# A change to a kernel

A Trainium2 kernel in raw Bass. Each change is traced through the code before it is run; then its result is given, and at the end why.

## The inputs

From the reference program:

~~~python
kernel_name = 'mk_pixart_resid_d4_seqx_r8_c10e00'
~~~

The reference program's inputs, by name, type and shape:

~~~text
x: float32 [64, 64, 128]
ctx_1024: float32 [64, 64, 128]
condB_tau: float32 [64]
fside_BxS2_0: float32 [64, 64]
condB_pt: float32 [64]
_lenS2: int32 [64]
L0_xcond_Wq: float32 [128, 128]
L0_xcond_bq: float32 [128]
L0_xcond_Wk: float32 [128, 128]
L0_xcond_bk: float32 [128]
L0_xcond_Wv: float32 [128, 128]
L0_xcond_bv: float32 [128]
L0_xcond_Wo: float32 [128, 128]
L0_xcond_bo: float32 [128]
L0_ffn_g_info: float32 [12, 2, 128]
L0_ffn_W_qkv: float32 [128, 384]
L0_ffn_W_proj: float32 [128, 128]
L0_ffn_b_proj: float32 [128]
L1_xcond_Wq: float32 [128, 128]
L1_xcond_bq: float32 [128]
L1_xcond_Wk: float32 [128, 128]
L1_xcond_bk: float32 [128]
L1_xcond_Wv: float32 [128, 128]
L1_xcond_bv: float32 [128]
L1_xcond_Wo: float32 [128, 128]
L1_xcond_bo: float32 [128]
L1_ffn_Wg: float32 [128, 8]
L1_ffn_We: float32 [128, 128]
L1_ffn_be: float32 [128]
L2_xcond_W_a: float32 [128, 128]
L2_xcond_W_c: float32 [128, 256]
L2_ffn_gate_w: float32 [128, 8]
L2_ffn_sh_gate: float32 [128, 256]
L2_ffn_sh_up: float32 [128, 256]
L2_ffn_sh_down: float32 [256, 128]
L2_ffn_rt_gate: float32 [8, 128, 256]
L2_ffn_rt_up: float32 [8, 128, 256]
L2_ffn_rt_down: float32 [8, 256, 128]
L3_xcond_Wq: float32 [128, 128]
L3_xcond_bq: float32 [128]
L3_xcond_Wk: float32 [128, 128]
L3_xcond_bk: float32 [128]
L3_xcond_Wv: float32 [128, 128]
L3_xcond_bv: float32 [128]
L3_xcond_Wo: float32 [128, 128]
L3_xcond_bo: float32 [128]
L3_ffn_Wr: float32 [8, 128]
L3_ffn_br: float32 [8]
L3_ffn_W1: float32 [8, 512, 128]
L3_ffn_b1: float32 [8, 512]
L3_ffn_W2: float32 [8, 128, 512]
L3_ffn_b2: float32 [8, 128]
~~~

## The kernel

This version passes the check below. Parts that the changes do not touch are left out, as marked.

~~~python
from contextlib import ExitStack
import numpy as np
import concourse.bass as bass
from concourse import mybir
from concourse.alu_op_type import AluOpType as ALU
ACT = mybir.ActivationFunctionType
AX = mybir.AxisListType
F32 = mybir.dt.float32
BF16 = mybir.dt.bfloat16
I32 = mybir.dt.int32
U32 = mybir.dt.uint32
B, S, D = 64, 64, 128
H, E = 16, 8
G = H // 2
TOK = B * S
TILES = TOK // 128
CHUNK = 512
CHUNKS = TOK // CHUNK
TPC = CHUNK // 128
# ... lines 20 to 22 left out
NE = 8
# ... lines 24 to 26 left out
SLOTS = -(-(TOK // 128 + 8 - 1) // 4) * 4
TWO_ONES = float(np.array([0x3F803F80], np.uint32).view(np.float32)[0])
UNIT = 4
UNITS = B // UNIT
# ... lines 31 to 69 left out
def wait_reuse(eng, semaphore, value):
    if not isinstance(value, int) or value > 0:
        eng.wait_ge(semaphore, value)
def pipeline(eng, count, period, lag, step):
    first = -(-max(lag + 1, period) // period)
# ... lines 75 to 87 left out
def build(nc, a, out):
    ctx = ExitStack()
    with ctx:
        def sb(name, shape, dt=F32):
            return ctx.enter_context(nc.sbuf_tensor(name, shape, dt))
        def pb(name, banks):
# ... lines 94 to 104 stand in the diff
        xd = [xd_all[:, i] for i in range(2)]
# ... lines 106 to 108 left out
        ident = const("ident")
# ... lines 110 to 124 left out
        row_no = const("row_no")
        spare_row = const("spare_row")
# ... lines 127 to 136 left out
        stats = sb("stats", [128, TILES, 6])
# ... lines 138 to 144 stand in the diff
        tau_s = sb("tau_s", [128, B])
        dl = sb("dl", [64, 3, 64])
        dlb = sb("dlb", [64, 3, 64], BF16)
        delta_r = sb("delta_r", [128, TOK // 2], BF16)
# ... lines 149 to 165 left out
        kbd = [P_t[:, CHUNK * i:CHUNK * i + CHUNK] for i in range(2)]
# ... lines 167 to 173 stand in the diff
        n2 = [kbd[0], kbd[1], Pt[0], Pt[1], Pr[0]]
        sq = [P_t[:, CHUNK * c:CHUNK * c + CHUNK] for c in range(4)] + [work[1][:, CHUNK * c:CHUNK * c + CHUNK] for c in range(4)]
        simr = th[0][0:CHUNKS, :]
        gate = sb("gate", [128, 4, TILES])
        guide_pad = gate[:, :, :].rearrange("p j t -> p (j t)")[:, 0:3 * H]
        ones128 = sb("ones128", [128, 128])
        w1f = sb("w1f", [128, NE + D])
        be = sb("be", [128, D])
        Yt = QT[:, 0:TOK]
# ... lines 183 to 193 left out
        rw = sb("rw", [128, 2, NE])
        rb = sb("rb", [128, NE])
# ... lines 196 to 200 left out
        slot_e = sb("slot_e", [128, SLOTS], I32)
        slot_row = sb("slot_row", [128, SLOTS], I32)
        skip = sb("skip", [128, NE])
        wv = VB[:, :, :, :, :].rearrange("p b g i d -> p (b g i d)")
# ... lines 205 to 212 stand in the diff
        IN_COLS = [512, 512 + TPC]
        w_tile = [KT[:, IN_COLS[1] * i:IN_COLS[1] * i + IN_COLS[1]] for i in range(2)]
# ... lines 215 to 220 stand in the diff
        psT = pb("psT", 1)
        psY = pb("psY", 1)
        pair_and_o = [ctxT[:, 512 * i:512 * i + 512] for i in range(2)]
        logit3, oh3, *rt3 = [ctxT[:, 1024 + 256 * i:1280 + 256 * i] for i in range(6)]
        last_xT = [ctxT[:, 2560 + 512 * i:3072 + 512 * i] for i in range(3)]
        psS = [ps_sc[:, 512 * i:512 * i + 512] for i in range(2)]
        psP = [ps_sc[:, 1024 + 512 * i:1536 + 512 * i] for i in range(2)]
        psO = [ps_pt[:, 512 * i:512 * i + 512] for i in range(2)]
# ... lines 229 to 272 left out
        ots_ready = sem("ots_ready")
# ... lines 274 to 280 stand in the diff
        logit_ready = sem("logit_ready")
# ... lines 282 to 307 left out
        th_ready = sem("th_ready")
        mw_loaded = sem("mw_loaded")
# ... lines 310 to 312 left out
        group_step = sem("group_step")
# ... lines 314 to 322 left out
        chain_step = sem("chain_step")
# ... lines 324 to 331 stand in the diff
        logits_kept = sem("logits_kept")
        experts_loaded = sem("experts_loaded")
        tile_loaded = [sem(f"tile_loaded{i}") for i in range(4)]
        rows_out = [sem(f"rows_out{i}") for i in range(2)]
        rows_back = [sem(f"rows_back{i}") for i in range(4)]
        numbered = sem("numbered")
        row_nos = sem("row_nos")
# ... lines 339 to 344 left out
        sh_added = sem("sh_added")
        e_turned = sem("e_turned")
# ... lines 347 to 350 left out
        e_scaled = sem("e_scaled")
        e_weights = sem("e_weights")
        e_out = sem("e_out")
        e_y = sem("e_y")
        b2_loaded = sem("b2_loaded")
        ones_again = sem("ones_again")
# ... lines 357 to 363 stand in the diff
        def flat_part(m, j, q):
            first, n = GROUP_TILES[m][q]
            return ROUTE[m][j][:, NE * first:NE * (first + n)]
        def part(m, j, q):
# ... lines 368 to 375 stand in the diff
        sim_step = sem("sim_step")
# ... lines 377 to 401 left out
        SHARED_LN = [2, 3, 4, 5, 6]
        FULL = TOK // 128 + NE - 1
        MOE = [(5, 256, FULL, 0), (7, 512, FULL, FULL)]
# ... lines 405 to 407 left out
        def loads(m, k):
            return 16 * (m * of_slot[k % 4] + k // 4 + 1)
# ... lines 410 to 417 left out
        def _(sp):
# ... lines 419 to 477 left out
            def mixture(m):
# ... lines 479 to 494 left out
                else:
# ... lines 496 to 500 left out
                    for e in range(NE):
                        at = NE * n + 512 * e
# ... lines 503 to 512 left out
                for k in range(tiles):
                    if k >= 4:
                        sp.reg_load(rows[k % 4], slot_row[0:1, k:k + 1])
                    at = sp.snap(rows[k % 4], min_val=0, max_val=XS_ROWS - 128)
                    if k >= 4:
                        sp.wait_ge(e_xT, before + k - 3)
# ... lines 519 to 535 stand in the diff
            pool.memset(slots[:, :, :], 0.0).then_inc(zero_ready, 1)
# ... lines 537 to 546 left out
            def attention(l):
                wb = units_before[l]
                pool.wait_ge(w_loaded, W_DMAS * 16)
                def stage(u):
# ... lines 551 to 553 left out
                    for h in range(2):
                        at = (u * UNIT + 2 * h) * S
# ... lines 556 to 568 left out
                add_bias(1)
# ... lines 570 to 577 stand in the diff
                pauses += 1
# ... lines 579 to 593 stand in the diff
                    if t % 4 == 3 and t < (28 if m == 0 else 16):
                        pause()
                    if m == 1 and t == TILES - 3:
                        pool.memset(mark[:, :], 0.0).then_inc(nearly_out, 1)
            pool.tensor_copy(ident8[:, :], ident[0:CHUNKS, 0:CHUNKS]).then_inc(consts_ready, 1)
# ... lines 599 to 637 left out
            def mixture(m):
                ln, F, tiles, before = MOE[m]
# ... lines 640 to 646 stand in the diff
                for k in range(tiles):
                    i, j = k // 4 % 2, k % 4
# ... lines 649 to 656 stand in the diff
            for i in range(2):
                rows = slice(64 * i, 64 * i + 64)
# ... lines 659 to 666 left out
        def _(v):
# ... lines 668 to 703 left out
            def tile_stats(ln, t):
                if ln == 0:
                    v.wait_ge(x_loaded, 64)
                else:
                    v.wait_ge(x_updated, TILES * (ln - 1) + t + 1)
                v.bn_stats(stats[:, bass.ds(t, 1), :].rearrange("p o c -> p (o c)"),
                           X[:, bass.ds(t, 1), :].rearrange("p o d -> p (o d)")).then_inc(stats_ready, 1)
            def norms_of(ts, i):
                nonlocal n_ln
                n = n_ln
                v.wait_ge(stats_ready, TILES * 6 + ts.stop)
                variance(ts, ln_step, n)
                n_ln = n + CHAIN_STEPS
                def finish():
                    v.wait_ge(rsqrt_ready, 7 + i)
                    inverse_root(ts, ln_step, n + 5, root_inverted, 7 + i, norm_ready, 2 * (6 + i) + 1)
                return finish
# ... lines 721 to 728 left out
            def variance(ts, counter, n):
                me, mo, se, so = stats[:, ts, 1], stats[:, ts, 4], stats[:, ts, 2], stats[:, ts, 5]
                v.tensor_tensor(lnw[:, 0, ts], me, mo, ALU.add).then_inc(counter, 1)
                v.tensor_tensor(lnw[:, 1, ts], me, mo, ALU.subtract).then_inc(counter, 1)
                v.scalar_tensor_tensor(lnw[:, 2, ts], se, EPS * D, so, ALU.add, ALU.add).then_inc(counter, 1)
                v.wait_ge(counter, n + 2)
                v.scalar_tensor_tensor(lnw[:, 1, ts], lnw[:, 1, ts], 0.25, lnw[:, 1, ts], ALU.mult, ALU.mult).then_inc(counter, 1)
                v.wait_ge(counter, n + 4)
                v.scalar_tensor_tensor(lnw[:, 3, ts], lnw[:, 2, ts], 1.0 / D, lnw[:, 1, ts], ALU.mult, ALU.add).then_inc(counter, 1)
            def inverse_root(ts, counter, n, inverted, i, done, j):
# ... lines 739 to 745 stand in the diff
                v.scalar_tensor_tensor(t, t, -0.5, lnw[:, 3, ts], ALU.mult, ALU.mult).then_inc(counter, 1)
                v.wait_ge(counter, n + 2)
                v.scalar_tensor_tensor(rstd[:, ts], t, 1.5, y, ALU.add, ALU.mult).then_inc(done, 1)
                v.wait_ge(done, j)
                v.scalar_tensor_tensor(nmr[:, ts], lnw[:, 0, ts], -0.5, rstd[:, ts], ALU.mult, ALU.mult).then_inc(done, 1)
# ... lines 751 to 793 left out
            def attention(l):
                wb = units_before[l]
                masked = l == 1
                def scores(u):
# ... lines 798 to 809 left out
                    for t in range(2):
                        g = slice(HPR * t, HPR * t + HPR)
                        v.wait_ge(max_ready, 2 * n + t + 1)
                        v.tensor_tensor(pr[:, t], sc[:, :, g], mx4[:, :, g].unsqueeze(3).broadcast_to([128, RG, HPR, S]),
                                        ALU.subtract).then_inc(shifted, 1)
                def values(u):
# ... lines 816 to 830 stand in the diff
                    v.scalar_tensor_tensor(of_reg, of_reg, 0.5, reg_out[:, UNIT * u:UNIT * u + UNIT, :],
                                           ALU.mult, ALU.add).then_inc(ots_mixed, 1)
                def update(u):
# ... lines 834 to 838 left out
                    v.tensor_tensor(xt, psY[:, 0:256].rearrange("p (t d) -> p t d", d=D), xt, ALU.add).then_inc(x_updated, 2)
# ... lines 840 to 846 left out
                for u in range(UNITS + 3):
# ... lines 848 to 866 left out
                    if l == 3 and u in RANK_AT:
                        place(1, RANK_AT[u])
                    behind = 2 if l == 3 else 3
                    if behind <= u < UNITS + behind:
                        for t in (2 * (u - behind), 2 * (u - behind) + 1):
# ... lines 872 to 911 stand in the diff
                v.tensor_tensor_scan(flat_part(m, 4, q), not_first_of[size], flat_part(m, 1, q), 0.0, ALU.mult, ALU.add).then_inc(group_scan, 1)
            def rank_of(m, q, ps):
                v.wait_ge(group_rank, GROUPS * m + q + 1)
                v.tensor_tensor(part(m, 5, q), ps.rearrange("p (e t) -> p e t", e=NE), part(m, 1, q), ALU.mult).then_inc(group_step, 1)
            def place(m, q):
                n = GROUP_STEPS * (GROUPS * m + q)
                first, size = GROUP_TILES[m][q]
                ts = slice(first, first + size)
                v.wait_ge(group_step, n + 6)
                v.tensor_reduce(gate[:, 1, ts], part(m, 5, q).rearrange("p e t -> p t e"), AX.X, ALU.add).then_inc(group_step, 1)
# ... lines 922 to 940 stand in the diff
# ... lines 941 to 944 left out
                for k in range(2 * GROUPS + 2):
# ... lines 946 to 950 left out
                    elif q >= 0:
                        rank_of(0, q, psO[1][:, 64:128])
                        v.wait_ge(score_act, q + 1)
                        ts = slice(8 * q, 8 * q + 8)
# ... lines 955 to 962 left out
            def shared_hidden(c):
                for j in range(2):
# ... lines 965 to 967 left out
# ... lines 968 to 975 stand in the diff
                v.wait_ge(sim_step, 3)
                v.wait_ge(sim_pe, 3)
                v.tensor_scalar(n2[0][:, :], psS[0][:, :], n2g[:, 0:1], None, ALU.mult).then_inc(sim_act, 1)
# ... lines 979 to 1093 left out
            def mixture1():
# ... lines 1095 to 1113 left out
                v.scalar_tensor_tensor(rt[:, 1, :, :], rt[:, 3, :, :], float(CAP), oh[:, :, :], ALU.is_le, ALU.mult).then_inc(keep_step, 1)
                v.wait_ge(keep_step, 3)
                v.tensor_reduce(gate[:, 1, :], rt[:, 1, :, :].rearrange("p e t -> p t e"), AX.X, ALU.add).then_inc(keep_step, 1)
                v.wait_ge(keep_step, 4)
                v.tensor_tensor(gate[:, 1, :], gate[:, 1, :], gate[:, 3, :], ALU.mult).then_inc(keep_step, 1)
                v.wait_ge(keep_step, 5)
                v.wait_ge(y_kept, 2 * CHUNKS)
# ... lines 1121 to 1128 stand in the diff
                pipeline(v, CHUNKS, 2, 1, update)
            def attention2():
                norms(4)
                def step(k, turn, u, live):
                    s, r = u, (u + 1) % 2
                    if live(2):
                        v.wait_ge(s2_ready, k - 1)
                        wait_reuse(v, e2_ready, TPC * (k - 3))
                        v.tensor_reduce(nmx[s][:, :], psW[s][:, :].rearrange("p (t l) -> p t l", l=128), AX.X, ALU.max,
                                        negate=True).then_inc(nmx_ready, 1)
                    if live(0):
# ... lines 1140 to 1147 stand in the diff
                    if live(1):
# ... lines 1149 to 1159 left out
            def mixture(m):
                ln, F, tiles, before = MOE[m]
# ... lines 1162 to 1201 left out
                expert = lambda i: v.snap(experts[i], min_val=0, max_val=NE - 1)
# ... lines 1203 to 1206 left out
                else:
# ... lines 1208 to 1215 stand in the diff
                            wait_reuse(v, e_hidden, before + k - 1)
# ... lines 1217 to 1234 stand in the diff
                        v.tensor_copy(xT[s], (psT, psY)[s][:, 0:128]).then_inc(e_xT, 1)
                    if m == 0 and live(1):
                        r = (s + 1) % 2
                        v.wait_ge(e_act, before + k)
# ... lines 1239 to 1258 stand in the diff
            attention2()
# ... lines 1260 to 1264 left out
        def _(act):
# ... lines 1266 to 1311 left out
            def attention(l):
# ... lines 1313 to 1323 left out
                def take_pair_and_outputs(p, u):
                    n = wb + u
                    act.wait_ge(o_turned, n + 1)
                    act.wait_ge(pair_turned, p + 1)
                    act.wait_ge(y_ready, n)
                    wait_reuse(act, pair_logits, p - 1)
                    act.activation(pair_and_o[p % 2], psY[:, :], ACT.Copy).then_inc(o_evac, 1)
                def four_roots(j):
                    ts = slice(4 * j, 4 * j + 4)
                    act.wait_ge(chain_step, CHAIN_STEPS * j + 5)
# ... lines 1334 to 1344 stand in the diff
                    for c in range(4):
                        act.wait_ge(p_turned, 4 * n + c + 1)
                        act.activation(P_t[:, 512 * c:512 * c + 512], ps_pt[:, 512 * (c % 2):512 * (c % 2) + 512],
                                       ACT.Copy).then_inc(p_evac, 1)
# ... lines 1349 to 1352 left out
                for u in range(UNITS + 2):
                    if l == 3 and u >= PAIR_AT:
                        take_pair_and_outputs(u - PAIR_AT, u - 2)
                    elif u >= 2:
                        take_outputs(u - 2)
                    if 1 <= u <= UNITS:
# ... lines 1359 to 1373 stand in the diff
                act.activation(n2[1][:, :], n2[0][:, :], ACT.Sqrt).then_inc(sim_act, 1)
# ... lines 1375 to 1533 left out
        def _(pe):
            pe.wait_ge(w0_loaded, 32)
            as_bf16 = cst[:, 0:256].bitcast(BF16)
            def keep_clock(bank, n):
                for _ in range(n):
                    pe.matmul(bank, as_bf16[:, 0:128], as_bf16, start=True, stop=True)
# ... lines 1540 to 1578 left out
            def attention(l):
# ... lines 1580 to 1645 left out
                def project(u):
# ... lines 1647 to 1650 left out
                    p = u + 2 - PAIR_AT
                    o_cols = pair_and_o[p % 2][:, 256:512] if l == 3 and p >= 0 else ots[:, :]
                    for t in range(2):
                        mm = pe.matmul(psY[:, 128 * t:128 * t + 128], o_cols[:, 128 * t:128 * t + 128], w[:, 3, :],
# ... lines 1655 to 1668 stand in the diff
                    mm.then_inc(pair_logits, 1)
                for u in range(UNITS + 2):
                    if u < UNITS:
# ... lines 1672 to 1702 left out
                elif l == 0:
                    keep_clock(psS[0], 18)
                elif l == 2:
                    pe.wait_ge(l2_loaded, 80)
                    keep_clock(psS[0], 4)
# ... lines 1708 to 1737 stand in the diff
            def rank(m, q, at):
                n = GROUP_TILES[m][q][1]
                if m == 0:
                    wait_reuse(pe, placed, q - 1)
                    pe.wait_ge(logit_ready, q + 1)
# ... lines 1743 to 1749 stand in the diff
                    pe.matmul(at.rearrange("p (e t) -> p e t", e=NE), ones128[:, :], so_far(m, p).broadcast_to([128, NE, n]),
                              start=False, stop=False)
                pe.wait_ge(group_scan, GROUPS * m + q + 1)
                pe.matmul(at, below, flat_part(m, 1, q), start=False, stop=False)
                pe.matmul(at, ones128[:, :], flat_part(m, 4, q), start=False, stop=True).then_inc(group_rank, 1)
# ... lines 1755 to 1838 left out
            def mixture(m):
                ln, F, tiles, before = MOE[m]
# ... lines 1841 to 1846 stand in the diff
                    for j in range(TPC):
                        mm = pe.transpose((psT, psY)[k % 2][:, 128 * j:128 * j + 128], rows_of_x[0][:, TPC * k + j, 0:D], ident)
                    mm.then_inc(xt_in_psum, 1)
                def logits(c):
                    pe.wait_ge(xt_ready, CHUNKS * ln + c + 1)
                    if c % 2 == 0 and c > 0:
                        pe.wait_ge(logit_ready, c // 2)
                        pe.wait_ge(group_step, GROUP_STEPS * (c // 2 - 1) + 6)
                    for j in range(TPC):
                        at = 32 * (c % 2) + NE * j
# ... lines 1857 to 1866 left out
                def shared_down(c):
                    pe.wait_ge(sh_hid, 2 * c + 2)
                    wait_reuse(pe, sh_added, c)
                    for t in range(TPC):
                        for j in range(2):
                            at = (NE + 1) * 512 + 128 * j
# ... lines 1873 to 1875 left out
                if m == 0:
                    for k in range(2 * GROUPS + 2):
# ... lines 1878 to 1882 left out
                        if 1 <= k <= CHUNKS:
# ... lines 1884 to 1889 stand in the diff
                            shared_down(q)
                    pe.wait_ge(placed, GROUPS)
                    count(0, psO[1][:, 128:128 + NE])
# ... lines 1893 to 1903 left out
                if m == 0:
                    pe.wait_ge(sh_added, CHUNKS)
# ... lines 1906 to 1908 left out
                experts = [pe.alloc_register(f"expert{m}{i}") for i in range(4)]
                expert_in = lambda i: pe.snap(experts[i], min_val=0, max_val=NE - 1)
# ... lines 1911 to 1922 stand in the diff
                        pe.wait_ge(e_xT, before + k)
                        pe.wait_ge(e_weights, before + k)
                        wait_reuse(pe, e_h, before + k - 2)
# ... lines 1926 to 2079 left out
~~~

## The check

Each version is built for the chip and then run in the instruction-level simulator with its race detector on. The run must end, and the outputs must be finite and agree with the reference within bounds. A version can fail by a data race, a semaphore race, a deadlock, NaN or inf, wrong values, a read of memory that it has not written, or a refusal by the build. The simulator fills memory that was never written with NaN and refuses most reads of bytes that still belong to an earlier tile. The race detector takes semaphore waits and drains, with what follows from them, as order. Queue order serves between TensorE's matmuls and transposes, except in the row-tile case below; on another engine it does not order a compute instruction's write after an earlier compute instruction's read, whatever the distance. It also counts as data races, when nothing orders them, two engines on one PSUM bank and 32-partition quadrant, reads included; two matmuls from different row tiles of one tiling mode into one bank and quadrant; and two Pool instructions in which different Q7 cores both read or both write the same 16 partitions, the cores being counted from each operand's start partition. A wait on an engine's compute instruction covers its earlier compute instructions. Most reads of SBUF or PSUM bytes last written under another tensor's name are refused, padding included.

## Change 1, to the kernel above

~~~diff
--- before.py
+++ after.py
@@ -94,11 +94,14 @@
             return ctx.enter_context(nc.psum_tensor(name, [128, 512 * banks], F32))
         def sem(name):
             return ctx.enter_context(nc.semaphore(name))
-        X = sb("X", [128, TILES, D])
+        x_rows = sb("x_rows", [128, TILES, D + 3])
+        X = x_rows[:, :, 0:D]
+        row_rstd, row_nmr = x_rows[:, :, D + 1], x_rows[:, :, D + 2]
         ctxT = sb("ctxT", [128, TOK])
         QT = sb("QT", [128, TILES * (D + 2)])
-        ROW = [D + 2, D + 1]
-        rows_of_x = [QT[:, 0:TILES * w].rearrange("p (t d) -> p t d", d=w) for w in ROW]
+        ROW = [D + 2, D + 3]
+        rows_of_x = [QT[:, 0:TILES * ROW[0]].rearrange("p (t d) -> p t d", d=ROW[0]), x_rows]
+        NOWHERE = 2 * TOK
         KT = sb("KT", [128, TOK])
         VB = sb("VB", [128, B, G, 2, E + 1])
         xd_all = sb("xd", [128, 2, BPC, 2, S])
@@ -138,7 +141,7 @@
         lnw = sb("lnw", [128, 6, TILES])
         rstd = sb("rstd", [128, TILES])
         nmr = sb("nmr", [128, TILES])
-        work = [sb("work0", [128, 4 * CHUNK]), sb("work1", [128, 2 * CHUNK + 2 * TPC * (D + 2)])]
+        work = [sb("work0", [128, 4 * CHUNK]), sb("work1", [128, 2 * CHUNK + 2 * TPC * (D + 3)])]
         xn = [work[0][:, CHUNK * i:CHUNK * i + CHUNK].rearrange("p (t d) -> p t d", d=D) for i in range(2)]
         xts = [work[0][:, CHUNK * (2 + i):CHUNK * (3 + i)] for i in range(2)]
         tau_b = sb("tau_b", [128, B])
@@ -167,7 +170,7 @@
         Pt = [P_t[:, CHUNK * (2 + i):CHUNK * (3 + i)] for i in range(2)]
         Pr = [keys_by_head[0][:, 2 * i:2 * i + 2].rearrange("p b h s -> p (b h s)") for i in range(2)]
         sc2 = [work[1][:, CHUNK * i:CHUNK * i + CHUNK] for i in range(2)]
-        xl = [work[1][:, 2 * CHUNK + TPC * (D + 2) * i:2 * CHUNK + TPC * (D + 2) * (i + 1)] for i in range(2)]
+        xl = [work[1][:, 2 * CHUNK + TPC * (D + 3) * i:2 * CHUNK + TPC * (D + 3) * (i + 1)] for i in range(2)]
         th = [xl[i][:, 0:CHUNK] for i in range(2)]
         reg_s = [work[0][:, 4 * S * i:4 * S * i + 4 * S] for i in range(2)]
         reg_p = [th[i] for i in range(2)]
@@ -205,8 +208,10 @@
         ctx_mixed = wv[:, 5120:5120 + TOK]
         v_groups = VB[:, :, :, :, :].rearrange("p b g i d -> p (b g) i d")
         ys = xts
+        by_tile = lambda x: x.rearrange("p (t d) -> p t d", d=D)
         by_row = lambda x, m: x[:, 0:TPC * ROW[m]].rearrange("p (t d) -> p t d", d=ROW[m])
         to_row = [sb(f"to_row{i}", [128, TPC], U32) for i in range(2)]
+        tile_xn = [xn[0][:, i, :] for i in range(2)]
         xT = [Pr[i][:, 0:128] for i in range(2)]
         sh_h = [kbd, Pt]
         hT, act2 = Pt, sc2
@@ -215,6 +220,7 @@
         b2_all = KT[:, 2 * IN_COLS[1]:2 * IN_COLS[1] + NE * D]
         XS_ROWS = NE * TOK + (SLOTS - TILES) * 128
         xs_dram = [nc.dram_tensor(f"xs_dram{m}", [XS_ROWS, ROW[m]], F32).ap() for m in range(2)]
+        out_rows = out.rearrange("b s d -> (b s) d")
         ys_dram = nc.dram_tensor("ys_dram", [SLOTS * 128 + TOK, D], F32).ap()
         ps_sc = pb("ps_sc", RG)
         ps_pt = pb("ps_pt", 2)
@@ -274,7 +280,7 @@
         ots_mixed = sem("ots_mixed")
         y_ready = sem("y_ready")
         x_updated = sem("x_updated")
-        stored = sem("stored")
+        w_summed = sem("w_summed")
         w1f_loaded = sem("w1f_loaded")
         route_pe = sem("route_pe")
         logit_half = sem("logit_half")
@@ -324,8 +330,8 @@
         group_root = sem("group_root")
         group_log = sem("group_log")
         group_norm = sem("group_norm")
-        row_norm = sem("row_norm")
-        row_norm_v = sem("row_norm_v")
+        w_centred = sem("w_centred")
+        e_res = sem("e_res")
         pair_turned = sem("pair_turned")
         pair_xT = sem("pair_xT")
         pair_logits = sem("pair_logits")
@@ -357,7 +363,7 @@
         PLACE_STEPS = [0, 12, 24]
         GROUPS = CHUNKS // 2
         GROUP_STEPS = 7
-        GROUP_TILES = [[(8 * q, 8) for q in range(GROUPS)], [(0, 8), (8, 12), (20, 4), (24, 4), (28, 4)]]
+        GROUP_TILES = [[(8 * q, 8) for q in range(GROUPS)], [(0, 12), (12, 8), (20, 4), (24, 4), (28, 4)]]
         one_row = lambda x: x.rearrange("p e t -> p (e t)")
         ROUTE = [[one_row(x) for x in (logit[:, :, :], oh[:, :, :], rt[:, 0], rt[:, 1], rt[:, 2], rt[:, 3])],
                  [logit3, oh3, *rt3]]
@@ -368,8 +374,8 @@
             return flat_part(m, j, q).rearrange("p (e t) -> p e t", e=NE)
         LOGIT_AT = {t: 288 + NE * (t - (24 if q == 4 else first)) for q, (first, n) in enumerate(GROUP_TILES[1]) for t in range(first, first + n)}
         rank_at = lambda q: psT[:, 384:384 + NE * GROUP_TILES[1][q][1]]
-        KEEP_AT, BEST_AT, RANK_AT = {8: 0, 14: 1, 16: 2}, {9: 0, 15: 1, 17: 2}, {10: 0, 16: 1}
-        PAIR_AT, PAIRS = 5, 13
+        KEEP_AT, BEST_AT, RANK_AT = {8: 0, 12: 1, 14: 2, 16: 3}, {9: 0, 13: 1, 15: 2, 17: 3}, {10: 0, 14: 1, 16: 2}
+        PAIR_AT, PAIRS = 3, 15
         CHAIN_STEPS = 7
         gauss_ready = sem("gauss_ready")
         g_loaded = sem("g_loaded")
@@ -519,17 +525,14 @@
                     sp.dma_start(by_row(xl[k // 4 % 2], m)[:, k % 4, :], xs_dram[m][bass.ds(at, 128), :]).then_inc(tile_loaded[k % 4], 16)
                 for i in range(2):
                     sp.wait_ge(rows_out[i], 16 * of_half[i] * (m + 1))
+                if m == 1:
+                    return
                 ys_rows = ys_dram[SLOTS * 128:, :].rearrange("(t p) d -> p t d", p=128)
                 for q in range(4):
                     sp.dma_start(QT[:, 0:TOK].rearrange("p (t d) -> p t d", d=D)[:, 8 * q:8 * q + 8, :],
                                  ys_rows[:, 8 * q:8 * q + 8, :]).then_inc(rows_back[q], 16)
             mixture(0)
             mixture(1)
-            ov = out.rearrange("b s d -> (b s) d").rearrange("(t p) d -> p t d", p=128)
-            for q in range(4):
-                sp.wait_ge(x_updated, TILES * 7 + 8 * q + 8)
-                sp.dma_start(ov[:, 8 * q:8 * q + 8, :], X[:, 8 * q:8 * q + 8, :]).then_inc(stored, 16)
-            sp.wait_ge(stored, 64)
         @block.gpsimd
         def _(pool):
             pool.memset(ones128[:, :], 1.0).then_inc(consts_ready, 1)
@@ -570,8 +573,8 @@
                 for u in range(2, UNITS):
                     stage(u)
                     add_bias(u)
-                    if l == 3 and u in (12, 13, 14):
-                        scatter(1, 0, 3 * (u - 12), min(3 * (u - 12) + 3, 8))
+                    if l == 3 and u >= 12:
+                        scatter(1, 0, 3 * (u - 12), 3 * (u - 12) + 3)
             pauses = 0
             def pause():
                 nonlocal pauses
@@ -579,15 +582,11 @@
                 pool.memset(xd_all[:, 0].rearrange("p b j s -> p (b j s)"), 0.0).then_inc(paused, 1)
                 pool.wait_ge(paused, pauses)
             def scatter(m, q, first, last):
-                at, n = GROUP_TILES[m][q]
-                ts = slice(at, at + n)
+                at = GROUP_TILES[m][q][0]
                 if first == 0:
                     pool.wait_ge(placed, GROUPS * m + q + 1)
                     if m == 0:
                         pool.wait_ge(scored, q + 1)
-                    else:
-                        pool.tensor_copy(rows_of_x[1][:, ts, D], row_no[:, ts]).then_inc(numbered, 1)
-                        pool.wait_ge(numbered, q + 2)
                 for t in range(at + first, at + last):
                     pool.indirect_dma_start(xs_dram[m][:, :], bass.IndirectOffsetOnAxis(dest[:, t:t + 1], 0),
                                             rows_of_x[m][:, t, :], None).then_inc(scattered, 16)
@@ -640,7 +639,8 @@
                 if m == 0:
                     pool.wait_ge(x_updated, TILES * 4)
                     pool.tensor_copy(rows_of_x[0][:, :, D], row_no).then_inc(numbered, 1)
-                    pool.wait_ge(numbered, 1)
+                    pool.tensor_scalar(x_rows[:, :, D], row_no, -128.0 * SLOTS - NOWHERE, None, ALU.add).then_inc(numbered, 1)
+                    pool.wait_ge(numbered, 2)
                     pool.wait_ge(zeroed, 32)
                 for q in range(m, len(GROUP_TILES[m])):
                     scatter(m, q, 0, GROUP_TILES[m][q][1])
@@ -649,8 +649,13 @@
                     if j == 0:
                         pool.wait_ge(row_nos, row_groups * m + k // 4 + 1)
                     pool.wait_ge(e_y, before + k + 1)
-                    pool.indirect_dma_start(ys_dram[:, :], bass.IndirectOffsetOnAxis(to_row[i][:, j:j + 1], 0),
-                                            ys[i][:, 128 * j:128 * j + 128], None).then_inc(rows_out[i], 16)
+                    y = ys[i][:, 128 * j:128 * j + 128]
+                    row = bass.IndirectOffsetOnAxis(to_row[i][:, j:j + 1], 0)
+                    if m == 0:
+                        pool.indirect_dma_start(ys_dram[:, :], row, y, None).then_inc(rows_out[i], 16)
+                    else:
+                        pool.indirect_dma_start(out_rows, row, y, None, bounds_check=TOK - 1,
+                                                oob_is_err=False).then_inc(rows_out[i], 16)
             mixture(0)
             pool.wait_ge(e_weights, MOE[0][2])
             pool.wait_ge(e_out, MOE[0][2])
@@ -739,7 +744,7 @@
                 v.reciprocal(lnw[:, 5, ts], lnw[:, 4, ts]).then_inc(inverted, 1)
                 v.wait_ge(inverted, i)
                 newton(ts, counter, n, done, j)
-            def newton(ts, counter, n, done, j):
+            def newton(ts, counter, n, done, j, rstd=rstd, nmr=nmr):
                 y, t = lnw[:, 5, ts], lnw[:, 1, ts]
                 v.tensor_tensor(t, y, y, ALU.mult).then_inc(counter, 1)
                 v.wait_ge(counter, n + 1)
@@ -816,15 +821,20 @@
                     n = wb + u
                     o = psT[:, 0:288].rearrange("p (g d) -> p g d", d=E + 1)
                     v.wait_ge(pv_ready, n + 1)
-                    if l == 3 and u + 1 in KEEP_AT:
-                        keep_logits(KEEP_AT[u + 1])
-                    if l == 3 and u + 1 in RANK_AT:
-                        rank_of(1, RANK_AT[u + 1], rank_at(RANK_AT[u + 1]))
+                    if u < UNITS - 1:
+                        keep_and_rank(u + 1)
                     v.reciprocal(rden[:, :], o[:, :, E]).then_inc(rden_ready, 1)
                     v.wait_ge(rden_ready, n + 1)
                     wait_reuse(v, o_turned, n)
                     v.tensor_tensor(o_rows[:, :].rearrange("p (g d) -> p g d", d=E), o[:, :, 0:E],
                                     rden[:, :].unsqueeze(2).broadcast_to([128, 2 * H, E]), ALU.mult).then_inc(ots_ready, 1)
+                    if u == UNITS - 1:
+                        keep_and_rank(u + 1)
+                def keep_and_rank(u):
+                    if l == 3 and u in KEEP_AT:
+                        keep_logits(KEEP_AT[u])
+                    if l == 3 and u in RANK_AT:
+                        rank_of(1, RANK_AT[u], rank_at(RANK_AT[u]))
                 def mix_registers(u):
                     of_reg = ots[:, :].rearrange("p (b s) -> p b s", s=S)[:, :, 0:REG]
                     v.wait_ge(o_evac, wb + u + 1)
@@ -872,40 +882,44 @@
                             tile_stats(UPD_OF[l] + 1, t)
                     if l == 3 and u == UNITS + 1:
                         four_variances(7)
-                        rank_of(1, 2, rank_at(2))
-                        place(1, 2)
+                        rank_of(1, 3, rank_at(3))
+                        place(1, 3)
                         four_norms(7)
             def four_variances(j):
                 v.wait_ge(stats_ready, TILES * 7 + 4 * j + 4)
                 variance(slice(4 * j, 4 * j + 4), chain_step, CHAIN_STEPS * j)
             def four_norms(j):
                 v.wait_ge(group_root, j + 1)
-                newton(slice(4 * j, 4 * j + 4), chain_step, CHAIN_STEPS * j + 5, group_norm, 2 * j + 1)
+                newton(slice(4 * j, 4 * j + 4), chain_step, CHAIN_STEPS * j + 5, group_norm, 2 * j + 1, row_rstd, row_nmr)
             def keep_logits(q):
                 first, n = GROUP_TILES[1][q]
                 at = LOGIT_AT[first]
                 v.wait_ge(pair_logits, (first + n) // 2)
-                v.tensor_tensor(part(1, 0, q), psT[:, at:at + NE * n].rearrange("p (t e) -> p e t", e=NE),
-                                rb[:, :].unsqueeze(2).broadcast_to([128, NE, n]), ALU.add).then_inc(logits_kept, 1)
+                v.wait_ge(group_norm, (first + n) // 2)
+                lg = part(1, 0, q)
+                v.tensor_tensor(lg, psT[:, at:at + NE * n].rearrange("p (t e) -> p e t", e=NE),
+                                row_rstd[:, first:first + n].unsqueeze(1).broadcast_to([128, NE, n]), ALU.mult).then_inc(logits_kept, 1)
+                v.wait_ge(logits_kept, 2 * q + 1)
+                v.tensor_tensor(lg, lg, rb[:, :].unsqueeze(2).broadcast_to([128, NE, n]), ALU.add).then_inc(logits_kept, 1)
             def best_of(m, q):
                 lg, one, diff, eq = [part(m, j, q) for j in range(4)]
                 first, size = GROUP_TILES[m][q]
                 n = GROUP_STEPS * (GROUPS * m + q)
                 ts = slice(first, first + size)
-                by_tile = lambda x: x.rearrange("p e t -> p t e")
+                tile_first = lambda x: x.rearrange("p e t -> p t e")
                 over = lambda j: gate[:, j, ts].unsqueeze(1).broadcast_to([128, NE, size])
                 if m == 0:
                     v.wait_ge(logit_ready, q + 1)
                 else:
-                    v.wait_ge(logits_kept, q + 1)
-                v.tensor_reduce(gate[:, 0, ts], by_tile(lg), AX.X, ALU.max).then_inc(group_step, 1)
+                    v.wait_ge(logits_kept, 2 * q + 2)
+                v.tensor_reduce(gate[:, 0, ts], tile_first(lg), AX.X, ALU.max).then_inc(group_step, 1)
                 v.wait_ge(group_step, n + 1)
                 v.tensor_tensor(diff, lg, over(0), ALU.subtract).then_inc(group_step, 1)
                 v.wait_ge(group_step, n + 2)
                 v.scalar_tensor_tensor(eq, diff, 0.0, first_w.unsqueeze(2).broadcast_to([128, NE, size]),
                                        ALU.is_equal, ALU.mult).then_inc(group_step, 1)
                 v.wait_ge(group_step, n + 3)
-                v.tensor_reduce(gate[:, 1, ts], by_tile(eq), AX.X, ALU.max).then_inc(group_step, 1)
+                v.tensor_reduce(gate[:, 1, ts], tile_first(eq), AX.X, ALU.max).then_inc(group_step, 1)
                 v.wait_ge(group_step, n + 4)
                 v.tensor_tensor(one, eq, over(1), ALU.is_equal).then_inc(group_step, 1)
                 v.wait_ge(group_step, n + 5)
@@ -922,19 +936,16 @@
                 v.wait_ge(group_step, n + 7)
                 v.tensor_copy(dest[:, ts], gate[:, 1, ts]).then_inc(placed, 1)
             def last_groups():
-                v.wait_ge(group_norm, 16)
-                for t in range(30, TILES):
-                    v.tensor_scalar(rows_of_x[1][:, t, 0:D], X[:, t, :], rstd[:, t:t + 1], nmr[:, t:t + 1],
-                                    ALU.mult, ALU.add).then_inc(row_norm_v, 1)
-                for q in (3, 4):
-                    keep_logits(q)
-                    best_of(1, q)
-                    rank_of(1, q, rank_at(q))
-                    place(1, q)
+                keep_logits(4)
+                best_of(1, 4)
+                rank_of(1, 4, rank_at(4))
+                place(1, 4)
             def dispatch():
                 norms(5)
                 v.wait_ge(mw_loaded, 48)
                 v.wait_ge(zeroed, 32)
+                v.wait_ge(w_summed, 1)
+                v.scalar_tensor_tensor(rw[:, 1, :], psP[1][:, 0:NE], -1.0 / D, rw[:, 1, :], ALU.mult, ALU.add).then_inc(w_centred, 1)
                 def rows(k):
                     for t in range(k * TPC + TPC // 2, k * TPC + TPC):
                         v.tensor_scalar(rows_of_x[0][:, t, 0:D], X[:, t, :], rstd[:, t:t + 1], nmr[:, t:t + 1],
@@ -968,8 +979,8 @@
                     v.tensor_tensor(sh_h[c % 2][j][:, :], sc2[j][:, :], psP[j][:, :], ALU.mult).then_inc(sh_hid, 1)
             def shared_add(c):
                 v.wait_ge(sh_out, c + 1)
-                xc = X[:, c * TPC:c * TPC + TPC, :].rearrange("p t d -> p (t d)")
-                v.tensor_tensor(xc, psO[0][:, :], xc, ALU.add).then_inc(sh_added, 1)
+                xc = X[:, c * TPC:c * TPC + TPC, :]
+                v.tensor_tensor(xc, by_tile(psO[0][:, :]), xc, ALU.add).then_inc(sh_added, 1)
             def classes():
                 v.wait_ge(sim_pe, 1)
                 v.tensor_copy(n2g[:, :], psY[:, 0:1]).then_inc(sim_step, 1)
@@ -1121,8 +1132,8 @@
                 def update(k, turn, u, live):
                     if live(0):
                         v.wait_ge(y_gated, TPC * (k + 1))
-                        xc = X[:, bass.ds(k * TPC, TPC), :].rearrange("p t d -> p (t d)")
-                        v.tensor_tensor(xc, Yt[:, bass.ds(k * CHUNK, CHUNK)], xc, ALU.add).then_inc(x_updated, TPC)
+                        xc = X[:, bass.ds(k * TPC, TPC), :]
+                        v.tensor_tensor(xc, by_tile(Yt[:, bass.ds(k * CHUNK, CHUNK)]), xc, ALU.add).then_inc(x_updated, TPC)
                     if live(1):
                         for t in range(TPC):
                             tile_stats(4, (k - 1) * TPC + t)
@@ -1140,8 +1151,8 @@
                         normalise_half(4, k, u)
                     if live(4):
                         v.wait_ge(th_ready, k - 3)
-                        xc = X[:, bass.ds((k - 4) * TPC, TPC), :].rearrange("p t d -> p (t d)")
-                        v.tensor_tensor(xc, th[s][:, :], xc, ALU.add).then_inc(x_updated, TPC)
+                        xc = X[:, bass.ds((k - 4) * TPC, TPC), :]
+                        v.tensor_tensor(xc, by_tile(th[s][:, :]), xc, ALU.add).then_inc(x_updated, TPC)
                     if live(5):
                         for t in range(TPC):
                             tile_stats(5, (k - 5) * TPC + t)
@@ -1208,8 +1219,17 @@
                     v.wait_ge(staged, 2 * units_before[4])
                     v.wait_ge(experts_loaded, 16 * (5 + 2 * NE))
                     v.wait_ge(b2_loaded, 16)
+                def rows_at(k):
+                    return by_row(xl[k // 4 % 2], 1)[:, k % 4, :]
+                def normalise_tile(k):
+                    x = rows_at(k)
+                    v.wait_ge(tile_loaded[k % 4], loads(1, k))
+                    wait_reuse(v, e_turned, before + k - 1)
+                    v.tensor_scalar(tile_xn[k % 2], x[:, 0:D], x[:, D + 1:D + 2], x[:, D + 2:D + 3], ALU.mult, ALU.add).then_inc(e_scaled, 1)
                 def expert_step(k, live):
                     s, i, j = k % 2, k // 4 % 2, k % 4
+                    if m == 1 and k == 0:
+                        normalise_tile(0)
                     if live(0):
                         v.reg_load(experts[j], slot_e[0:1, k:k + 1])
                         if m == 0:
@@ -1217,18 +1237,28 @@
                         else:
                             wait_reuse(v, e_h, before + k - 1)
                         v.tensor_copy(w_tile[s][:, 0:cols], wv[:, bass.ds(expert(j) * cols, cols)]).then_inc(e_weights, 1)
+                    if m == 1 and live(0):
+                        if k + 1 < tiles:
+                            normalise_tile(k + 1)
+                        v.wait_ge(e_scaled, before + k + 1)
+                        x = rows_at(k)[:, 0:D]
+                        v.tensor_tensor(x, x, b2_all[:, bass.ds(expert(j) * D, D)], ALU.add).then_inc(e_res, 1)
                     if m == 1 and live(3):
                         b, c = k - 3, (k - 3) % 4
                         v.wait_ge(e_out, before + b + 1)
                         if c == 0:
                             wait_reuse(v, rows_out[b // 4 % 2], outs_ahead(m, b))
+                        v.wait_ge(e_res, b + 1)
                         v.tensor_tensor(ys[b // 4 % 2][:, 128 * c:128 * c + 128], psO[b % 2][:, 0:128],
-                                        b2_all[:, bass.ds(expert(c) * D, D)], ALU.add).then_inc(e_y, 1)
+                                        rows_at(b)[:, 0:D], ALU.add).then_inc(e_y, 1)
                     if live(0) and (j == 3 or k == tiles - 1):
                         v.wait_ge(e_turned, before + k + 1)
                         wait_reuse(v, rows_out[i], outs_ahead(m, k))
-                        v.tensor_tensor(to_row[i][:, 0:j + 1], by_row(xl[i], m)[:, 0:j + 1, D], spare_row[:, k - j:k + 1],
-                                        ALU.max).then_inc(row_nos, 1)
+                        numbers = by_row(xl[i], m)[:, 0:j + 1, D]
+                        if m == 0:
+                            v.tensor_tensor(to_row[i][:, 0:j + 1], numbers, spare_row[:, k - j:k + 1], ALU.max).then_inc(row_nos, 1)
+                        else:
+                            v.tensor_scalar(to_row[i][:, 0:j + 1], numbers, float(NOWHERE), None, ALU.add).then_inc(row_nos, 1)
                     if live(0):
                         v.wait_ge(e_turned, before + k + 1)
                         wait_reuse(v, e_hidden, before + k - 1)
@@ -1239,20 +1269,20 @@
                         wait_reuse(v, e_out, before + k - 2)
                         v.tensor_tensor(hT[r][:, 0:F], act2[r][:, 0:F], psS[r][:, F:2 * F], ALU.mult).then_inc(e_h, 1)
                 straight(tiles, 1 if m == 0 else 3, expert_step)
-                if m == 0:
-                    v.wait_ge(sh_added, CHUNKS)
+                if m == 1:
+                    return
+                v.wait_ge(sh_added, CHUNKS)
                 for q in range(4):
-                    v.wait_ge(rows_back[q], 16 * (m + 1))
+                    v.wait_ge(rows_back[q], 16)
                     for k in range(2 * q, 2 * q + 2):
-                        xc = X[:, k * TPC:k * TPC + TPC, :].rearrange("p t d -> p (t d)")
-                        v.tensor_tensor(xc, QT[:, k * CHUNK:k * CHUNK + CHUNK], xc, ALU.add).then_inc(x_updated, TPC)
-                    if m == 0:
-                        for t in range(8 * q, 8 * q + 8):
-                            tile_stats(6, t)
-                        if q == 1:
-                            finish_first = norms_of(slice(0, TILES // 2), 0)
-                        if q == 2:
-                            finish_first()
+                        xc = X[:, k * TPC:k * TPC + TPC, :]
+                        v.tensor_tensor(xc, by_tile(QT[:, k * CHUNK:k * CHUNK + CHUNK]), xc, ALU.add).then_inc(x_updated, TPC)
+                    for t in range(8 * q, 8 * q + 8):
+                        tile_stats(6, t)
+                    if q == 1:
+                        finish_first = norms_of(slice(0, TILES // 2), 0)
+                    if q == 2:
+                        finish_first()
             def second_norms():
                 norms_of(slice(TILES // 2, TILES), 1)()
                 v.wait_ge(norm_ready, 2 * 7 + 2)
@@ -1334,11 +1364,6 @@
                     act.activation(lnw[:, 4, ts], lnw[:, 3, ts], ACT.Ln).then_inc(group_log, 1)
                     act.wait_ge(group_log, j + 1)
                     act.activation(lnw[:, 5, ts], lnw[:, 4, ts], ACT.Exp, scale=-0.5).then_inc(group_root, 1)
-                def normalise_rows(first, last):
-                    act.wait_ge(group_norm, 2 * (first // 4) + 2)
-                    for t in range(first, last):
-                        act.activation(rows_of_x[1][:, t, 0:D], X[:, t, :], ACT.Identity, bias=nmr[:, t:t + 1],
-                                       scale=rstd[:, t:t + 1]).then_inc(row_norm, 1)
                 def turned(u):
                     n = wb + u
                     wait_reuse(act, pv_ready, n)
@@ -1359,15 +1384,10 @@
                         turned(u - 1)
                     if u < UNITS:
                         exponentials(u)
-                    if l == 3 and u >= PAIR_AT - 1:
-                        normalise_rows(2 * (u - PAIR_AT + 1), 2 * (u - PAIR_AT + 1) + 2)
                 if l == 3:
-                    four_roots(7)
                     act.wait_ge(pair_turned, PAIRS + 1)
                     act.activation(last_xT[0][:, 0:256], psS[0][:, 0:256], ACT.Copy).then_inc(pair_xT, 1)
-                    normalise_rows(28, 30)
-                    act.wait_ge(pair_turned, PAIRS + 2)
-                    act.activation(last_xT[1], psS[1][:, :], ACT.Copy).then_inc(pair_xT, 1)
+                    four_roots(7)
             def classes():
                 take_all(1, 0)
                 act.wait_ge(sim_act, 1)
@@ -1655,14 +1675,17 @@
                                        start=True, stop=True)
                     mm.then_inc(y_ready, 1)
                 def turn_pair(p):
-                    pe.wait_ge(row_norm, 2 * p + 2)
                     for t in range(2):
-                        mm = pe.transpose(psY[:, 128 * t:128 * t + 128], rows_of_x[1][:, 2 * p + t, 0:D], ident)
+                        mm = pe.transpose(psY[:, 128 * t:128 * t + 128], X[:, 2 * p + t, :], ident)
                     mm.then_inc(pair_turned, 1)
                 def route_pair(p):
                     for q, (first, n) in enumerate(GROUP_TILES[1]):
                         if 2 * p == first:
-                            wait_reuse(pe, logits_kept, q)
+                            wait_reuse(pe, logits_kept, 2 * q - 1)
+                    if p == 0:
+                        pe.wait_ge(w_centred, 1)
+                    if p == PAIRS - 1:
+                        pe.wait_ge(group_step, GROUP_STEPS * (GROUPS + 2) + 6)
                     for t in range(2):
                         mm = pe.matmul(psT[:, LOGIT_AT[2 * p + t]:LOGIT_AT[2 * p + t] + NE],
                                        pair_and_o[p % 2][:, 128 * t:128 * t + 128], rw[:, 1, :], start=True, stop=True)
@@ -1708,30 +1731,18 @@
                     for c in range(4):
                         project_a(c)
             def last_groups():
-                rank(1, 2, rank_at(2))
-                pe.wait_ge(row_norm, 2 * PAIRS + 2)
+                rank(1, 3, rank_at(3))
+                pe.wait_ge(x_updated, TILES * 7)
                 for t in range(2):
-                    mm = pe.transpose(psS[0][:, 128 * t:128 * t + 128], rows_of_x[1][:, 2 * PAIRS + t, 0:D], ident)
+                    mm = pe.transpose(psS[0][:, 128 * t:128 * t + 128], X[:, 2 * PAIRS + t, :], ident)
                 mm.then_inc(pair_turned, 1)
-                pe.wait_ge(group_step, GROUP_STEPS * (GROUPS + 2) + 6)
+                keep_clock(psP[1], 2)
                 pe.wait_ge(pair_xT, 1)
+                pe.wait_ge(group_step, GROUP_STEPS * (GROUPS + 3) + 6)
                 for t in range(2):
                     at = LOGIT_AT[2 * PAIRS + t]
                     mm = pe.matmul(psT[:, at:at + NE], last_xT[0][:, 128 * t:128 * t + 128], rw[:, 1, :], start=True, stop=True)
                 mm.then_inc(pair_logits, 1)
-                keep_clock(psP[1], 2)
-                pe.wait_ge(row_norm, 30)
-                pe.wait_ge(row_norm_v, 2)
-                for t in range(TPC):
-                    mm = pe.transpose(psS[1][:, 128 * t:128 * t + 128], rows_of_x[1][:, 28 + t, 0:D], ident)
-                mm.then_inc(pair_turned, 1)
-                rank(1, 3, rank_at(3))
-                pe.wait_ge(pair_xT, 2)
-                pe.wait_ge(group_step, GROUP_STEPS * (GROUPS + 3) + 6)
-                for t in range(TPC):
-                    mm = pe.matmul(psT[:, LOGIT_AT[28 + t]:LOGIT_AT[28 + t] + NE], last_xT[1][:, 128 * t:128 * t + 128],
-                                   rw[:, 1, :], start=True, stop=True)
-                mm.then_inc(pair_logits, 2)
                 rank(1, 4, rank_at(4))
                 count(1, psS[0][:, 0:NE])
             so_far = lambda m, q: part(m, 4, q)[:, :, GROUP_TILES[m][q][1] - 1:GROUP_TILES[m][q][1]]
@@ -1743,7 +1754,7 @@
                     wait_reuse(pe, group_step, GROUP_STEPS * (q - 1) + 6 if q else 0)
                 else:
                     wait_reuse(pe, placed, GROUPS + q)
-                    wait_reuse(pe, logits_kept, q + 1)
+                    wait_reuse(pe, logits_kept, 2 * q + 1)
                 pe.matmul(at, ones128[:, :], region[n], start=True, stop=False)
                 wait_reuse(pe, group_scan, GROUPS * m + q)
                 for p in range(q):
@@ -1841,6 +1852,7 @@
                 pe.wait_ge(mw_loaded, 48)
                 if m == 0:
                     keep_clock(psP[1], 28)
+                    pe.matmul(psP[1][:, 0:NE], ones128[:, :], rw[:, 1, :], start=True, stop=True).then_inc(w_summed, 1)
                 def turn_rows(k):
                     normalised(ln, k)
                     wait_reuse(pe, xt_ready, CHUNKS * ln + k - 1)
@@ -1884,6 +1896,7 @@
                             logits(k - 1)
                         if k == 2:
                             pe.wait_ge(experts_loaded, 16 * 5)
+                            pe.wait_ge(w_centred, 1)
                         if k % 2 == 0 and q >= 0:
                             shared_in(q)
                         elif q >= 0:
@@ -1911,12 +1924,10 @@
                 def expert_step(k, live):
                     s, j = k % 2, k % 4
                     if live(0):
-                        if m == 0:
-                            pe.wait_ge(e_scaled, k + 1)
-                        else:
-                            pe.wait_ge(tile_loaded[k % 4], loads(m, k))
+                        x = by_row(xl[k // 4 % 2], 0)[:, j, 0:D] if m == 0 else tile_xn[s]
+                        pe.wait_ge(e_scaled, before + k + 1)
                         wait_reuse(pe, e_xT, before + k - 1)
-                        pe.transpose((psT, psY)[s][:, 0:128], by_row(xl[k // 4 % 2], m)[:, j, 0:D], ident).then_inc(e_turned, 1)
+                        pe.transpose((psT, psY)[s][:, 0:128], x, ident).then_inc(e_turned, 1)
                     if live(1):
                         r = (s + 1) % 2
                         pe.reg_load(experts[(j + 3) % 4], slot_e[0:1, k - 1:k])
~~~

### Trace

1. The hunks, in order.
   - X becomes a view of `x_rows` [128, 32, 131]; columns 129 and 130 hold rstd and nmr. `ROW` becomes [130, 131], and `NOWHERE` = 8192.
   - `work1` and `xl` grow to a stride of 131.
   - `by_tile`, `tile_xn` (on `xn[0]`) and `out_rows` are new.
   - Semaphores `w_summed`, `w_centred` and `e_res` are new; `stored`, `row_norm` and `row_norm_v` go.
   - `GROUP_TILES[1]` becomes (0,12), (12,8), (20,4), (24,4), (28,4), with new KEEP, BEST and RANK tables, `PAIR_AT` 3 and `PAIRS` 15.
   - SP drops the final copy. Pool scatters raw rows, and mixture 1 scatters straight into `out`.
   - VectorE: a `newton` target, `keep_logits` in two steps, `normalise_tile`, the residual add, and `rw` centring.
   - ScalarE drops `normalise_rows`. PE turns raw X and waits on `w_centred`.

2. Algebra. Logits should be rstd·(x−mean)·W + b. The sum over d of W comes from `ones128` × `rw[:,1,:]`; each weight loses sum/128. Then raw x times centred W equals (x−mean)·W, `keep_logits` multiplies by `row_rstd`, and `rb` is added. `nmr` is −mean·rstd: `lnw[:,0]` is a sum of two half-means, times −0.5. This agrees.

3. Centring order. PE's matmul into `psP[1][:,0:NE]` follows `keep_clock(psP[1], 28)` on one queue and increments `w_summed`. VectorE waits for 1, and its read ends in `w_centred`. The next PE write of `psP[1]` comes from `shared_in`, behind `pe.wait_ge(w_centred, 1)` at k == 2. At k = 0 and 1 `turn_rows` writes psT/psY and `logits` writes another region; the lines of `logits` name `at = 32*(c%2)+NE*j` with its bank left out. VectorE waits `mw_loaded` 48 before rewriting `rw`. The matmul reads `rw` before the rewrite through `w_summed`. In-place input and output coincide, at one PSUM input. Does m = 0's logits use `rw[:,0]`, untouched? The index 1 belongs to the last mixture, as `route_pair` uses it. Closed.

4. Routing PSUM map. `LOGIT_AT` for groups 0 to 4: 288 + 8·(t−first), q = 4 using t−24. Group 0 has 12 tiles: 288..383. `rank_at(0)` is 384..479, 96 columns. Values use `psT[:,0:288]`. All fit in 512.

5. Pair schedule. At u ≥ 3, `take_pair_and_outputs(u−3, u−2)`; u runs to 17, so p is 0 to 14, which is 15 pairs; `PAIRS` = 15, with the last pair (tiles 30, 31) in `last_groups`. Each pair needs X updated for tiles 2p, 2p+1. X for unit u−2... pair p is turned at around u = p+3, and y of unit n is ready then. `turn_pair` formerly waited `row_norm`, which implied x_updated; now it carries no wait. The call site lies in left-out lines 1672 to 1702. `take_pair_and_outputs` waits `pair_turned` p+1 and `y_ready` n, n = wb+u−2, so the turning shares psY with projections: columns 0:256 for both the transpose and y, and 256:512 for outputs. The transpose into psY must follow VectorE's `update` read of the previous y, whose increment is `x_updated`. Pair p turned beside unit u−2 = p+1 outputs, so y of unit p precedes; VectorE's update of unit p must read psY before the turn overwrites it, and it produces exactly X tiles 2p and 2p+1. An existing `x_updated` wait before the o-transposes into psY is plausible and is needed by bank sharing, but those lines are left out.

6. `project` index. `p = u + 2 − PAIR_AT` gives p = u−1 for unit u; `take_pair_and_outputs(u'−3, u'−2)` with u = u'−2 gives p = u−1. Consistent. For u = 0, p = −1 and `ots` is used.

7. KEEP timing. `keep_and_rank(u+1)` sits in `values(u)`. KEEP_AT 8: group 0 needs 6 `pair_logits` (p = 0..5) and `group_norm` 12. `four_norms(j)` gives 2 each, so `group_norm` ≥ (first+n)/2 = 6 means three groups of four: tiles 0 to 11. (12+8)/2 = 10 is five groups. 24/2 = 12, 28/2 = 14, 32/2 = 16. Units match.

8. Can group 0's wait stall? Pair 5 is taken at ScalarE u = 8, and `route_pair(5)` follows on PE. `values` at VectorE's loop u: `values(u−1)` probably runs at loop u, so KEEP_AT key 8 is called in `values(7)` at loop 8. It needs `pair_logits` 6, so PE must do pair 5 without anything VectorE emits later. It needs o_turned for unit 6 (u−2), y ready 5, and `x_updated` for unit 5. Formerly pair p was taken at u = p+5 with KEEP key 8: group 0 of 8 tiles needed pairs 0..3, pair 3 taken at u = 8. The same loop position: last pair taken at u equal to the key. Now 12 tiles need pair 5, taken at 5+3 = 8. Key 12: pair 9 at 12. Old key 14: group (8,12), pair 9 at 14. Key 14: pair 11 at 14; key 16: pair 13 at 16. Old key 16: pair 11 at 16. The relation is retained exactly.

9. Norm readiness at those keys. `four_norms(2)` covers tiles 8 to 11, produced by updates 4 and 5. Formerly normalise_rows(2(u−4)) at loop u needed norm group of tiles 2(u−4).. : at u = 8 tiles 8, 9, so `group_norm` 6 was needed by ScalarE at loop 8's end. Now VectorE itself waits for 6 within loop 8's `values`. If `four_norms(2)` is emitted by VectorE after that point, the wait never ends. Stats: `behind` = 2, at loop u stats are taken for tiles 2(u−2), 2(u−2)+1, so tiles 10, 11 come at u = 7. Variance of group 2 then at u = 7 end or u = 8, the norms after ScalarE's `four_roots(2)`. Group 7's stats (30, 31) come at u = 17 = UNITS+1, with `four_variances(7)`, rank and `four_norms(7)` following in that loop. So group j's stats end at u = 2j+3, and group 2's at 7. The `four_norms` calls for the other groups are among lines 848 to 866, left out.

10. Bound from the old code. Old normalise_rows at ScalarE loop u = 2j+4 for the first tiles of group j needed `group_norm` 2j+2, and old pair 2j was turned for loop 2j+5. With key 8 the old VectorE waited for pair 3 only, norms 2. So the old code required group 2's norms before pair 4, taken at loop 9. Four_norms(2) in loop 8 after or before `values`: the loop body's position decides. The new key 12 needs group 4, stats ended at u = 11; key 14 group 5, at 13; key 16 group 6, at 15. Each key is one loop after its stats; the author's spacing is uniform, and key 17 `four_norms(7)` shares its loop with the stats. Norm emission early in loop 2j+4 or in 2j+3 satisfies it; the lines are left out.

11. The last group. rank_of(1,3), place(1,3) before `four_norms(7)`. PE `last_groups`: rank 3 waits `logits_kept` 2·3+1 = 7; is the q = 3 second increment 8? In `rank`, the q+1 earlier meant group q kept, now 2q+1 only the first step; but `group_scan` later covers it. The wait guards psT reading by the PE write of `rank_at`: the PSUM read is the first step. Correct. `route_pair` at group start waits 2q−1, the first step of q−1. Correct.
   Bank sharing: `route_pair(14)` writes psT at 384−96.. while VectorE's rank_of(2) reads; the wait on `group_step` 7·(4+2)+6 = 48 orders it. ScalarE: `pair_turned` 16 then copy, then `four_roots(7)`. VectorE's four_norms(7) waits for group_root 8 with nothing circular, as PE's chain asks `x_updated` 224 and group 3's rank.

12. Scatter sources. Column 128 of `x_rows` is written by Pool for all tiles in mixture 0, `numbered` 2. Column 129/130 come from `newton`; `placed` on group q follows `keep_logits`, which waits norms, including `nmr` as increment 2j+2. Pool thus has all 131 columns. In `attention(3)`, scatter of 12 tiles: u = 12..15, 3 each, 12 total, first == 0 waits `placed`. Place(1,0) at loop 10. Fine. Each SP load takes 128 rows × 131.

13. Row numbers. Column 128 holds row − 2048·… : row_no = 128·SLOTS + t·128+p by the old `ys_dram` layout; SLOTS = ceil(39/4)·4 = 40, so value = token − 8192. Unwritten `xs_dram` rows are zeroed, so adding 8192 gives 8192 > 4095, skipped by `bounds_check`. fp32 exact; U32 output. `xs_dram` zeroing lines are left out, width 131 against the zero source being a matter of `ROW`.

14. Expert step m = 1. xl halves serve k//4%2. `rows_at(b)` is read at step k = b+3 with b's half; SP reloads slot k%4 of that half for tile b+8 after `e_xT` before + (b+8) − 3, that is, transposition of tile b+4 done, index b+5. VectorE emits e_xT for tile b+4 in step b+4, after its ys add in step b+3, so a wait covers earlier ones. `to_row` reads likewise. `e_res` write of rows k follows `e_scaled` k+1; the ys read waits `e_res` b+1.
   `normalise_tile(k+1)` in step k: `e_turned` before+k guards tile k−1's `tile_xn`. tile_loaded waits: tile k+1 load asks `e_xT` before+k−2. No cycle. `tile_xn` in `work0` 0:256; `ys` is in `xts`. The scatters read `to_row[i]`, and its next write is guarded by `rows_out`.

15. `e_scaled` before + k+1: m = 0 gave FULL = 39 increments, one per tile, so before = 39 continues. SP's end: waits `rows_out` for both halves, 2·of_half·16; output written. Mixture 1's residual: b2 plus x plus y, with x including nothing else. Every token is routed to one slot, if capacity drops none; `ys` of MOE 1 was ungated before too. Weights staged in left-out lines.

16. Forecast. The riskiest access is the `turn_pair` read of X, which has no wait of its own; printed code closes psY reuse only by left-out lines, while `update` reading the same bank must precede any PE write there. The norm wait in step 9 rests on hidden loop order with regular spacing. No printed line yields a failure, so a pass is expected, with a residual risk of a stall or race.

Verdict before the run: it passes the check (chance of passing: 70 in 100).

### Result

The version passed the check.

## Why change 1 passed

A near version failed with a data race:

~~~text
PsumBankConflict: PSUM bank conflict (core 0): Activation READ(ps_sc) and the earlier PE WRITE(ps_sc) both use PSUM bank 2, partitions 0-31, and nothing orders them: the earlier instruction is PE instruction #5107 and engine Activation is only synchronized with PE instructions through #5106.
Prior Instruction I-16624 :  PE Matmult wait:S[mw_loaded]>=48 out=[dt.float32@ps_sc_set+1024:[[2048, 128], [1, 8]]] in=[dt.float32@rw_set+8:[[16, 128], [1, 8]], dt.float32@ones128_set:[[128, 128], [1, 128]]] start_tensor_calc=True stop_tensor_calc=True tile_size=(128, 128) tile_position=(0, 0)  update:S[w_summed]++1
[cut]
~~~

From that version to this one:

~~~diff
--- before.py
+++ after.py
@@ -946,5 +946,5 @@
                 v.wait_ge(zeroed, 32)
                 v.wait_ge(w_summed, 1)
-                v.scalar_tensor_tensor(rw[:, 1, :], psP[0][:, 0:NE], -1.0 / D, rw[:, 1, :], ALU.mult, ALU.add).then_inc(w_centred, 1)
+                v.scalar_tensor_tensor(rw[:, 1, :], psP[1][:, 0:NE], -1.0 / D, rw[:, 1, :], ALU.mult, ALU.add).then_inc(w_centred, 1)
                 def rows(k):
                     for t in range(k * TPC + TPC // 2, k * TPC + TPC):
@@ -1852,6 +1852,6 @@
                 pe.wait_ge(mw_loaded, 48)
                 if m == 0:
-                    pe.matmul(psP[0][:, 0:NE], ones128[:, :], rw[:, 1, :], start=True, stop=True).then_inc(w_summed, 1)
                     keep_clock(psP[1], 28)
+                    pe.matmul(psP[1][:, 0:NE], ones128[:, :], rw[:, 1, :], start=True, stop=True).then_inc(w_summed, 1)
                 def turn_rows(k):
                     normalised(ln, k)
~~~

The near version broke at the bank taken by the weight-sum matmul. The near version wrote it to `psP[0]`. The message gives `ps_sc_set+1024`, which is 4096 bytes and so bank 2. It reports that a ScalarE read of that bank is ordered only through PE instruction #5106, while the matmul is #5107. Likely the read takes an earlier stage's bank-2 data; the read is cut and its line is not printed.

The deciding rule is in the check and in the Trainium skill's PSUM page: two engines on one bank and quadrant need order, reads included.

The version that passes writes `pe.matmul(psP[1][:, 0:NE], ones128[:, :], rw[:, 1, :], start=True, stop=True)`, which is bank 3, after `keep_clock(psP[1], 28)`. That filler already wrote bank 3 at this place in the passing kernel, so its earlier users were already ordered before PE. PE queue order puts the sum after the filler, so the filler cannot overwrite it.

VectorE then reads behind `v.wait_ge(w_summed, 1)`, and `pe.wait_ge(w_centred, 1)` at `k == 2` precedes the first `shared_in`.

On a chip. No chip run of this version is shown, and a pass in the simulator leaves that open.

The trace in hindsight. The forecast was right. Step 3 closed the VectorE side of `psP[1]` but did not ask which earlier reader could still hold that bank, the question the near version's message raises.

Step 7's "`group_norm` 12" is false: `(first + n) // 2` is 6, as its next words say. Step 11's "384−96.." is false: `route_pair(14)` writes tiles 28 and 29 at columns 320 to 335. Step 13's "row − 2048·…" is false: 128·40 + 8192 = 13312 is subtracted from `row_no`.

Steps 5, 9 and 10 rested on left-out lines, and step 8 on a guessed position of `values`. The pass settles the doubts about `turn_pair` and the norm waits for the simulator.

To carry over. When a change adds a PE write to a PSUM bank at a stage boundary, check which engine may still be reading that bank from the previous stage, as well as the reader of the new result.
